# A change to a kernel

A Trainium2 kernel in raw Bass. Each change is traced through the code before it is run; then its result is given, and at the end why.

## The inputs

The reference program's inputs, by name, type and shape:

~~~text
L0_attn_x: float32 [16, 256, 128]
L0_attn_w_qkv: float32 [384, 128]
L0_attn_b_qkv: float32 [384]
L0_attn_w_o: float32 [128, 128]
L0_attn_b_o: float32 [128]
L0_ffn_Wqkv: float32 [384, 128]
L0_ffn_bqkv: float32 [384]
L0_ffn_Wo: float32 [128, 128]
L0_ffn_bo: float32 [128]
L0_ffn_g1: float32 [128]
L0_ffn_be1: float32 [128]
L0_ffn_g2: float32 [128]
L0_ffn_be2: float32 [128]
L0_ffn_Wg: float32 [8, 128]
L0_ffn_W1: float32 [8, 128, 512]
L0_ffn_b1: float32 [8, 512]
L0_ffn_W2: float32 [8, 512, 128]
L0_ffn_b2: float32 [8, 128]
~~~

## The kernel

This version passes the check below. Parts that the changes do not touch are left out, as marked.

~~~python
from contextlib import ExitStack
import concourse.bass as bass
from concourse import mybir
F32 = mybir.dt.float32
BF16 = mybir.dt.bfloat16
I32 = mybir.dt.int32
ALU = mybir.AluOpType
ACT = mybir.ActivationFunctionType
AX = mybir.AxisListType
P = 128
B1, L1 = 16, 256
H1, C1 = 16, 8
SCALE1 = 1.0 / float(P) ** 0.5
EPS = 1e-5
NT = B1 * L1 // P
# ... lines 16 to 18 left out
LAST = B1 - 1
# ... lines 20 to 22 left out
def first_layer(nc, x, w_qkv, b_qkv, w_o, b_o, ident, identh, minus_half, xs, out, kept, loads2, loaded2):
    with ExitStack() as ctx:
        def sb(name, shape, dt=F32):
            return ctx.enter_context(nc.sbuf_tensor(name, shape, dt))
        def pb(name, shape, dt=F32):
            return ctx.enter_context(nc.psum_tensor(name, shape, dt))
        def sem(name):
            return ctx.enter_context(nc.semaphore(name))
# ... lines 31 to 40 left out
        x_all = sb("x_all", [P, NT, P])
# ... lines 42 to 59 left out
        on = sb("on", [P, 2, P])
# ... lines 61 to 71 left out
        S = {n: sem(n) for n in names}
# ... lines 73 to 108 left out
        def _(pe):
            T = nc.tensor
            def begin(*name):
                bank, before = turns[name]
                pe.wait_ge(S[f"free{bank}"], before)
                return bank
            bank = begin("w")
            pe.wait_ge(S["consts"], 2)
# ... lines 117 to 166 left out
            def scores(b, h):
# ... lines 168 to 171 left out
                elif h < 5:
                    pe.wait_ge(S["a_free"], 16 * B1)
# ... lines 174 to 279 left out
        def _(dve):
# ... lines 281 to 292 left out
            def keys_in(b):
                bank, before = turns[("k", b)]
                dve.wait_ge(S[f"full{bank}"], before + 1)
# ... lines 296 to 300 left out
                dve.wait_ge(S[f"free{bank}"], before + 1)
                dve.sem_inc(S["k_ok"])
            def residual(b):
                bank, before = turns[("out", b)]
                dve.wait_ge(S[f"full{bank}"], before + 1)
                dve.wait_ge(S["xnb_ok"], b + 1)
                dve.wait_ge(S["x1_ok"], b)
                V.tensor_tensor(out=r1[:, :, :], in0=misc[bank][:, 0:2 * P].rearrange("p (c d) -> p c d", c=2),
                                in1=xnb_all[:, 2 * b:2 * b + 2, :], op=ALU.add).then_inc(S[f"free{bank}"], 1)
            def residual_stats(b):
                bank, before = turns[("out", b)]
                dve.wait_ge(S[f"free{bank}"], before + 1)
                ln_stats(1, b, r1, mv_r)
            def maxima(b, n):
                h = n ^ 2
                dve.wait_ge(S["a_full"], 16 * b + n + 1)
                if n % 8 == 0 and b >= 2:
                    bank, before = turns[("max", b - 2, n // 8)]
                    dve.wait_ge(S[f"full{bank}"], before + 1)
                V.tensor_reduce(nmax[:, b % 2, :, h], psA[:, n % 2, :].rearrange("p (c m) -> p c m", c=2),
                                AX.X, ALU.max, negate=True).then_inc(S["a_free"], 1)
            def normalise(b, hf):
# ... lines 323 to 325 left out
                bank, before = turns[("tokens", b, hf)]
                dve.wait_ge(S[f"full{bank}"], before + 1)
# ... lines 328 to 330 left out
                V.tensor_tensor(out=on[:, :, hf * 64:(hf + 1) * 64].rearrange("p c (k e) -> p c k e", e=C1),
                                in0=o[:, :, :, 0:C1],
                                in1=rden[:, :, :].unsqueeze(3).broadcast_to([P, 2, 8, C1]),
                                op=ALU.mult).then_inc(S[f"free{bank}"], 1)
# ... lines 335 to 369 left out
            dve.wait_ge(S["consts"], 2)
            V.tensor_reduce(same32[:, :], ident[:, :].rearrange("p (g r) -> p r g", r=32), AX.X,
                            ALU.add).then_inc(S["m_step"], 1)
            dve.wait_ge(S["m_step"], 1)
            V.tensor_reduce(rows_of[:, :], same32[:, 0:24].rearrange("p (i c) -> p i c", c=C1), AX.X,
                            ALU.add).then_inc(S["m_step"], 1)
            dve.wait_ge(S["m_step"], 2)
            V.tensor_tensor(rows_of[:, :], rows_of[:, :], same32[:, 24:27], ALU.add).then_inc(S["m_step"], 1)
# ... lines 378 to 390 left out
        def _(act):
            A = nc.scalar
            def ready(*name):
                bank, before = turns[name]
                act.wait_ge(S[f"full{bank}"], before + 1)
                return bank
            def turned_x(b):
# ... lines 398 to 401 left out
                A.activation(xnT[:, b % 2, :], misc[bank][:, 0:L1], ACT.Copy).then_inc(S[f"free{bank}"], 1)
# ... lines 403 to 411 left out
            def values_in(b):
                bank = ready("v", b)
                act.wait_ge(S["av_done"], count(4 * (b - SLOTS + 1)))
                A.activation(v32[:, b % SLOTS, :, :, 0:C1],
                             misc[bank][:, 0:2 * P].rearrange("p (a h c) -> p a h c", a=2, c=C1),
                             ACT.Copy).then_inc(S[f"free{bank}"], 1)
                _, before = turns[("v", b)]
                act.wait_ge(S[f"free{bank}"], before + 1)
                act.sem_inc(S["v_ok"])
            def max_rows(b, hf):
                act.wait_ge(S[f"mrow{hf}"], 32 * b)
                bank = ready("max", b, hf)
                A.activation(mT[:, hf, :], misc[bank][0:HALF, 0:L1], ACT.Copy).then_inc(S[f"free{bank}"], 1)
            def out_rows(b, hf):
# ... lines 426 to 428 left out
                A.activation(osb[:, hf, :], psO[:, :], ACT.Copy).then_inc(S["o_ev"], 1)
# ... lines 430 to 435 left out
            def iteration(i):
                here, next_, done = fits(i, 0), fits(i, 1), fits(i, -1)
                for g in range(8):
# ... lines 439 to 455 left out
                    if g == 7 and done:
# ... lines 457 to 459 left out
                        A.activation(onT[:, :], misc[bank][:, 0:L1], ACT.Identity, bias=bv_col[:, :]
# ... lines 461 to 465 left out
                turned_x(b)
                queries_in(b)
                if b == 0:
                    act.wait_ge(S["v_zero"], 2)
                values_in(b)
            act.wait_ge(S["ld_v"], 32)
            max_rows(0, 0)
            for i in range(LAST + 3):
                iteration(i)
        @block.gpsimd
        def _(pool):
            G = nc.gpsimd
            G.memset(ident[:, :], 0.0).then_inc(S["consts"], 1)
            G.memset(brow[:, :, :, :], 0.0).then_inc(S["brow0"], 1)
            pool.wait_ge(S["consts"], 1)
            G.affine_select(out=ident[:, :], in_=ident[:, :], compare_op=ALU.not_equal, fill=1.0, base=0,
                            pattern=[[-1, P]], channel_multiplier=1).then_inc(S["consts"], 1)
            pool.wait_ge(S["brow0"], 1)
# ... lines 484 to 487 left out
            G.memset(minus_half[:, :], -0.5).then_inc(S["consts"], 1)
            G.memset(wqk[:, :, :, :], 0.0).then_inc(S["w_zero"], 1)
            pool.wait_ge(S["consts"], 3)
            def ln_scale(kind, b, mv):
                step = f"ln{kind}_step"
                pool.wait_ge(S[f"aggr{kind}"], b + 1)
                G.tensor_scalar(ve[kind][:, :], mv[:, :, 1], EPS, None, ALU.add).then_inc(S[step], 1)
                G.tensor_scalar(nm[kind][:, :], mv[:, :, 0], -1.0, None, ALU.mult).then_inc(S[step], 1)
# ... lines 496 to 498 left out
            def norm_x(b):
                pool.wait_ge(S["xn_ok"], b)
                ln_scale(0, b, mv_x[:, 2 * b:2 * b + 2, :])
                if b >= 2:
                    bank, before = turns[("xT", b - 2)]
                    pool.wait_ge(S[f"full{bank}"], before + 1)
                for c in range(2):
                    last = G.tensor_scalar(xn[:, b % 2, c, :], x_all[:, 2 * b + c, :], nm[0][:, c:c + 1],
                                           rs[0][:, c:c + 1], ALU.add, ALU.mult)
                last.then_inc(S["xn_ok"], 1)
            def add_bo(b):
                pool.wait_ge(S["xn_ok"], b + 1)
                G.tensor_tensor(xnb_all[:, 2 * b:2 * b + 2, :], xn[:, b % 2, :, :],
                                bo_row[:, :].unsqueeze(1).broadcast_to([P, 2, P]), ALU.add).then_inc(S["xnb_ok"], 1)
            def spread(b):
                pool.wait_ge(S["k_ok"], b + 1)
                pool.wait_ge(S["b_full"], count(16 * (b - SLOTS + 1)))
                G.tensor_tensor(km[:, b % SLOTS, :, :],
                                kraw[:, b % SLOTS, 0, :].unsqueeze(1).broadcast_to([P, 3, L1]),
                                rows_of[:, :].unsqueeze(2).broadcast_to([P, 3, L1]), ALU.mult).then_inc(S["km_ok"], 1)
            def add_attention(b):
# ... lines 520 to 525 left out
                G.tensor_tensor(x_all[:, 2 * b:2 * b + 2, :], nr[:, :, :], x_all[:, 2 * b:2 * b + 2, :],
                                ALU.add).then_inc(S["x1_ok"], 1)
# ... lines 528 to 551 left out
        def _(sp):
# ... lines 553 to 556 left out
            def max_rows(b, hf):
                bank, before = turns[("max", b, hf)]
                sp.wait_ge(S[f"free{bank}"], before + 1)
# ... lines 560 to 563 left out
            def x1_over(b):
                sp.wait_ge(S["x1_ok"], b + 1)
                sp.dma_start(xs[(L1 // 32) * b:(L1 // 32) * (b + 1), :, :].rearrange("p j d -> p (j d)"),
                             x_all[:, 2 * b:2 * b + 2, :].rearrange("p c d -> p (c d)")).then_inc(S["stored"], 16)
            def x1_out(b):
                sp.dma_start(out[b * L1:(b + 1) * L1, :].rearrange("(p c) d -> p c d", p=P),
                             x_all[:, 2 * b:2 * b + 2, :]).then_inc(kept, 16)
            def iteration(i):
                if fits(i, 0):
                    max_rows(i, 1)
                if fits(i, -3):
                    x1_over(i - 3)
                    x1_out(i - 3)
# ... lines 577 to 580 left out
            sp.wait_ge(S["brow0"], 1)
            for k in range(2):
                whole = b_qkv[k * P:(k + 1) * P].rearrange("(o i g c) -> o i g c", o=1, g=4, c=C1)
                to = brow[:, k, :, :].rearrange("p t (g r) -> p t g r", r=32)
                for i in range(3):
                    sp.dma_start(to[:, 0, :, i * C1:(i + 1) * C1], whole[:, i, :, :]).then_inc(S["ld_b"], 16)
                sp.dma_start(to[:, 1, :, 0:C1], whole[:, 3, :, :]).then_inc(S["ld_b"], 16)
            load_x(2)
            sp.dma_start(bv_col[:, :], b_qkv[2 * P:3 * P].rearrange("(p o) -> p o", o=1),
                         allow_slow_non_contiguous=True).then_inc(S["ld_v"], 16)
            sp.dma_start(bo_row[:, :], b_o.partition_broadcast(P)).then_inc(S["ld_v"], 16)
            load_x(3)
            for to, source in loads2:
                sp.dma_start(to, source, allow_slow_non_contiguous=True).then_inc(loaded2, 16)
            max_rows(0, 0)
            for i in range(LAST + 3):
                iteration(i)
# ... lines 598 to 604 stand in the diff
NSTEP = NT // 2
NE, DF = 8, 512
NS = (B1 * L1 + NE * (P - 1)) // P
REGION = NT * P + P
LAST_ROW = NE * REGION + (NS - NT) * P
YROW = P + 16
NPAD = NE + NS - NT
CHUNK = 8
# ... lines 613 to 625 left out
def second_attention(nc, parameters, loaded2, loads2, ident, identh, minus_half, xs, y_all, logits, w, loaded, loads,
                     y_sorted, slots, slot_i, base, sorting, sent):
    u_nat, wg_nat, u_col, rows = parameters
    with ExitStack() as ctx:
        def sb(name, shape, dt=F32):
            return ctx.enter_context(nc.sbuf_tensor(name, shape, dt))
        def pb(name):
            return ctx.enter_context(nc.psum_tensor(name, [P, 512], F32))
        uT = sb("uT", [P, 4, P])
        wgT = sb("wgT", [P, NE])
        zeros = sb("zeros", [P, NPAD, YROW])
        before = sb("before", [P, P])
        every = sb("every", [P, P])
        pref = sb("pref", [P, NE])
# ... lines 640 to 643 left out
        run = [sb(f"run{k}", [P, CHUNK // 2 + CHUNK, NE]) for k in range(2)]
# ... lines 645 to 658 left out
        same = sb("same", [P, 8])
        mask = sb("mask", [P, P], BF16)
# ... lines 661 to 667 left out
        qT2 = sb("qT2", [P, 2, H2, L1])
# ... lines 669 to 683 left out
        psS = [pb("psS0"), pb("psS1")]
        psP = [pb("psP0"), pb("psP1")]
        names = ["passed", "wT_full", "wT_ok", "same_ok", "zeros_ok", "zeroed", "consts", "sorting", "mine_ok",
                 "sums_full", "slots_ok", "pads_ok", "padded", "tail", "start_ok", "owner_ok", "rows_ok", "back_ok",
                 "q_zero", "mask_ok", "xst", "xagg", "xstep", "xrs_ok", "xn2_ok", "xnb2_ok", "xy_full", "xy_read",
                 "qk_full", "q_ok", "k_ok", "vo_full", "v2_ok", "r2_ok", "s_full", "m_step", "max_ok", "p_ok",
                 "rd_ok", "pn_ok", "pt_full", "pt_ok", "al_full", "att_ok", "lg_ok", "yst", "yagg", "ystep",
                 "yln_step", "y_ok", "y_kept", "ids_ok", "biases", "b1_full", "b2_full"]
        S = {n: ctx.enter_context(nc.semaphore("l2_" + n)) for n in names}
        def has(t, lag):
            return not isinstance(t, int) or 0 <= t - lag < NSTEP
        def pipeline(iteration):
            def run(eng):
# ... lines 697 to 703 left out
            return run
        def late(t):
            return isinstance(t, int) and t >= NSTEP
        block = ctx.enter_context(nc.Block())
        @block.tensor
        def _(pe):
            T = nc.tensor
            pe.wait_ge(loaded2, 16 * len(loads2))
            for k in range(4):
                last = T.transpose(psS[0][:, k * P:(k + 1) * P], u_nat[:, k, :], ident[:, :])
# ... lines 714 to 720 stand in the diff
                pe.wait_ge(S["q_ok"], NSTEP)
                pe.wait_ge(S["k_ok"], NSTEP)
                pe.wait_ge(S["slots_ok"], k)
                flat = mine[:, :, :].rearrange("p j e -> p (j e)")
                T.matmul(psQK[:, 0:CHUNK * NE], before[:, :], flat, start=True, stop=True)
                T.matmul(psQK[:, CHUNK * NE:2 * CHUNK * NE], every[:, :], flat, start=True,
                         stop=True).then_inc(S["sums_full"], 1)
            def iteration(t, m):
                if has(t, 1):
# ... lines 730 to 732 left out
                    for k in range(2):
                        last = T.matmul(psQK[:, k * L1:(k + 1) * L1], uT[:, k, :], xy[:, (m - 1) % 2, 0:L1],
                                        start=True, stop=True)
                    last.then_inc(S["qk_full"], 1)
                if has(t, 1) or has(t, 5):
                    pe.wait_ge(S["v2_ok"], count(min(t - 1, NSTEP) if isinstance(t, int) else t - 1))
                    pe.wait_ge(S["r2_ok"], count(t - 5))
                    if has(t, 1):
                        for c in range(2):
                            last = T.matmul(psVO[:, c * P:(c + 1) * P], xy[:, (m - 1) % 2, c * P:(c + 1) * P],
                                            uT[:, 2, :], start=True, stop=True)
                    if has(t, 5):
                        pe.wait_ge(S["att_ok"], count(t - 4))
                        for c in range(2):
                            last = T.matmul(psVO[:, (2 + c) * P:(3 + c) * P], attT[:, c * P:(c + 1) * P],
                                            uT[:, 3, :], start=True, stop=True)
# ... lines 749 to 754 stand in the diff
                        pe.wait_ge(S["p_ok"], count(8 * (i - 1) + 4 * c + 4))
                        for h in range(H2):
                            at = psS[c][:, h * P:(h + 1) * P]
                            T.matmul(at, identh[:, :], mask[:, :], start=True, stop=False)
                            last = T.matmul(at, qT2[:, n, h, c * P:(c + 1) * P],
                                            kT2[:, n, c * P:(c + 1) * P], start=False, stop=True)
                        last.then_inc(S["s_full"], 1)
                if has(t, 0) or has(t, 7):
                    pe.wait_ge(S["xy_read"], count(t))
                    if has(t, 0):
                        pe.wait_ge(S["xn2_ok"], count(t + 1))
                        for c in range(2):
                            last = T.transpose(psXY[:, c * P:(c + 1) * P], x2n[:, m % 2, c, :], ident[:, :])
                    if has(t, 7):
                        pe.wait_ge(S["y_ok"], count(t - 6))
                        for c in range(2):
                            last = T.transpose(psXY[:, (2 + c) * P:(3 + c) * P], yout[:, (m - 7) % 2, c, :],
                                               ident[:, :])
                    last.then_inc(S["xy_full"], 1)
                if has(t, 4) or has(t, 8):
                    pe.wait_ge(S["att_ok"], count(min(t - 4, NSTEP) if isinstance(t, int) else t - 4))
# ... lines 776 to 785 left out
                    if has(t, 8):
                        pe.wait_ge(S["xy_read"], count(t))
                        for c in range(2):
                            last = T.matmul(psAL[:, L1 + NE * c:L1 + NE * (c + 1)],
                                            xy[:, (m - 1) % 2, (2 + c) * P:(3 + c) * P], wgT[:, :], start=True,
                                            stop=True)
                    last.then_inc(S["al_full"], 1)
                if has(t, 3):
                    i = t - 3
                    for c in range(2):
                        pe.wait_ge(S["pn_ok"], count(2 * i + c + 1))
                        pe.wait_ge(S["pt_ok"], count(2 * (i - 1) + c + 1))
                        for h in range(H2):
                            last = T.transpose(psP[c][:, h * P:(h + 1) * P], prob[:, (m - 3) % 2, c, h, :],
                                               ident[:, :])
                        last.then_inc(S["pt_full"], 1)
                if isinstance(t, int) and t in SORT_AT:
                    sums(SORT_AT[t])
                if isinstance(t, int) and t == BIAS_AT:
                    pe.wait_ge(loaded, 16 * len(loads))
                    pe.wait_ge(S["p_ok"], 8 * NSTEP)
                    T.transpose(psS[0][:, 0:NE * DF // P], w["b1n"][:, :], ident[0:NE * DF // P, 0:NE * DF // P]
                                ).then_inc(S["b1_full"], 1)
                    pe.wait_ge(S["biases"], 2)
                    for e in range(NE):
                        to = psS[e // 4][0:1, (e % 4) * P:(e % 4 + 1) * P]
                        for f in range(DF // P):
                            last = T.matmul(to, w["b1T"][:, e * 4 + f:e * 4 + f + 1], w["w2"][:, f, e * P:(e + 1) * P],
                                            start=(f == 0), stop=(f == DF // P - 1))
                    last.then_inc(S["b2_full"], 1)
            pipeline(iteration)(pe)
            sums(NT // CHUNK - 1)
# ... lines 818 to 833 stand in the diff
                    V.bn_stats(st_x[:, c, :], xs_flat[:, bass.ds(i * L1 + c * P, P)]).then_inc(S["xst"], 1)
                for c in range(2):
                    dve.wait_ge(S["xst"], count(2 * i + c + 1))
                    dve.sem_inc(S["passed"])
                    last = V.bn_aggr(mv_x[:, c, :], st_x[:, c, :])
                last.then_inc(S["xagg"], 1)
            def apply_x(i, n):
# ... lines 841 to 843 left out
                for c in range(2):
                    last = V.tensor_scalar(x2n[:, n, c, :], xs_flat[:, bass.ds(i * L1 + c * P, P)],
                                           nm_x[:, c:c + 1], rs_x[:, c:c + 1], ALU.add, ALU.mult)
                last.then_inc(S["xn2_ok"], 1)
            def maxima(i, c):
                dve.wait_ge(S["s_full"], count(2 * i + c + 1))
                V.tensor_reduce(nmax2[:, c, :], psS[c][:, :].rearrange("p (h k) -> p h k", h=H2), AX.X,
# ... lines 851 to 853 left out
                V.tensor_scalar(nbias[:, c, :], nmax2[:, c, :], SCALE2, None,
                                ALU.mult).then_inc(S["max_ok"], 1)
            Z = CHUNK // 2
            SORT_STEPS = 13
            def mark(k):
                mine_of = logits[:, k * CHUNK:(k + 1) * CHUNK, :]
                n = SORT_STEPS * k
                dve.wait_ge(S["lg_ok"], (k + 1) * CHUNK // 2)
                dve.wait_ge(S["consts"], 2)
                V.tensor_reduce(best[:, :], mine_of, AX.X, ALU.max).then_inc(S["sorting"], 1)
# ... lines 864 to 871 left out
                V.tensor_reduce(best[:, :], ranked[:, :, :], AX.X, ALU.max).then_inc(S["sorting"], 1)
# ... lines 873 to 876 left out
            def find(k):
                n = SORT_STEPS * k + 4
                dve.wait_ge(S["sums_full"], k + 1)
                V.tensor_copy(run[0][:, Z:, :].rearrange("p j e -> p (j e)"),
                              psQK[:, CHUNK * NE:2 * CHUNK * NE]).then_inc(S["sorting"], 1)
                dve.wait_ge(S["sorting"], n + 1)
                for step in range(3):
                    a, b = run[step % 2], run[1 - step % 2]
                    V.tensor_tensor(b[:, Z:, :], a[:, Z:, :], a[:, Z - 2 ** step:Z + CHUNK - 2 ** step, :],
                                    ALU.add).then_inc(S["sorting"], 1)
                    dve.wait_ge(S["sorting"], n + 2 + step)
                V.tensor_tensor(place[:, :, :], psQK[:, 0:CHUNK * NE].rearrange("p (j e) -> p j e", e=NE),
                                run[1][:, Z - 1:Z - 1 + CHUNK, :], ALU.add).then_inc(S["sorting"], 1)
                dve.wait_ge(S["sorting"], n + 5)
                V.tensor_tensor(place[:, :, :], place[:, :, :],
                                base[:, :].unsqueeze(1).broadcast_to([P, CHUNK, NE]), ALU.add
                                ).then_inc(S["sorting"], 1)
                dve.wait_ge(S["sorting"], n + 6)
                V.tensor_tensor(base[:, :], base[:, :], run[1][:, Z + CHUNK - 1, :], ALU.add
                                ).then_inc(S["sorting"], 1)
                V.tensor_tensor(place[:, :, :], place[:, :, :], mine[:, :, :], ALU.mult
                                ).then_inc(S["sorting"], 1)
                dve.wait_ge(S["sorting"], n + 8)
                these = slice(k * CHUNK, (k + 1) * CHUNK)
                V.tensor_reduce(slots[:, these], place[:, :, :], AX.X, ALU.add).then_inc(S["sorting"], 1)
                dve.wait_ge(S["sorting"], n + 9)
                V.tensor_copy(slot_i[:, these], slots[:, these]).then_inc(S["slots_ok"], 1)
            def finish_y(i, n, t):
                dve.wait_ge(S["yln_step"], 3 * i + 2)
                V.tensor_tensor(yg[:, :, :], yn[:, :, :], rows[:, 1:2, :].broadcast_to([P, 2, P]),
                                ALU.mult).then_inc(S["yln_step"], 1)
                dve.wait_ge(S["yln_step"], 3 * i + 3)
                dve.wait_ge(S["xy_full"], t)
                dve.wait_ge(S["y_kept"], count(i - 1))
                V.tensor_tensor(yout[:, n, :, :], yg[:, :, :], rows[:, 2:3, :].broadcast_to([P, 2, P]),
                                ALU.add).then_inc(S["y_ok"], 1)
            def iteration(t, m):
                if isinstance(t, int) and t in SORT_AT:
# ... lines 915 to 920 stand in the diff
                    V.tensor_scalar(kT2[:, (m - 1) % 2, :], psQK[:, L1:2 * L1], u_col[:, 1:2], None,
                                    ALU.add).then_inc(S["k_ok"], 1)
                if has(t, 0):
                    apply_x(t, m % 2)
                if has(t, 3):
                    i, n = t - 3, (m - 3) % 2
                    for c in range(2):
# ... lines 928 to 931 left out
                        V.tensor_tensor(out=prob[:, n, c, :, :], in0=prob[:, n, c, :, :],
                                        in1=rden2[:, c, :].unsqueeze(2).broadcast_to([P, H2, P]),
                                        op=ALU.mult).then_inc(S["pn_ok"], 1)
# ... lines 935 to 938 left out
                if has(t, 7):
# ... lines 940 to 942 left out
                    V.tensor_copy(y_all[:, bass.ds(i * 2, 2), 0:P], yout[:, n, :, :]).then_inc(S["y_kept"], 1)
                if late(t) and has(t, 6):
                    finish_y(t - 6, m % 2, t)
                if has(t, 5):
# ... lines 947 to 952 left out
                    V.tensor_tensor(out=r2[:, n, :, :], in0=psVO[:, L1:2 * L1].rearrange("p (c d) -> p c d", c=2),
                                    in1=y_all[:, bass.ds(i * 2, 2), 0:P], op=ALU.add).then_inc(S["r2_ok"], 1)
# ... lines 955 to 971 left out
                if isinstance(t, int) and t == BIAS_AT + 1:
                    dve.wait_ge(S["b2_full"], 1)
                    dve.wait_ge(S["ids_ok"], 3)
                    for k in range(2):
                        V.tensor_tensor(w["b2p"][0:1, k * 512:(k + 1) * 512], psS[k][0:1, :],
                                        w["b2r"][0:1, k * 512:(k + 1) * 512], ALU.add).then_inc(S["biases"], 1)
# ... lines 978 to 980 left out
            dve.wait_ge(S["slots_ok"], NT // CHUNK)
            done = SORT_STEPS * (NT // CHUNK)
            dve.wait_ge(S["sorting"], done)
            V.tensor_copy(pad_i[:, :], base[:, :]).then_inc(S["pads_ok"], 1)
# ... lines 985 to 993 left out
            V.tensor_scalar(full[:, :], number[:, 0:NT], float(P), None, ALU.mult)
            step(V.tensor_tensor(total[:, :], base[:, :], start[:, :], ALU.subtract))
            step(V.tensor_tensor(more[:, :, :], total[:, :].unsqueeze(2).broadcast_to([P, NE, NT]),
                                 full[:, :].unsqueeze(1).broadcast_to([P, NE, NT]), ALU.is_gt))
            step(V.tensor_reduce(ends[0][:, Y:], more[:, :, :], AX.X, ALU.add))
            V.tensor_scalar(hop[:, :], ends[0][:, Y:], -float(P), float(REGION), ALU.mult, ALU.add)
            for k in range(3):
                a, b = ends[k % 2], ends[1 - k % 2]
                step(V.tensor_tensor(b[:, Y:], a[:, Y:], a[:, Y - 2 ** k:Y + NE - 2 ** k], ALU.add))
            end = ends[1]
            step(V.tensor_tensor(past[:, :, :], end[:, Y:].unsqueeze(1).broadcast_to([P, NS, NE]),
                                 number[:, 0:NS].unsqueeze(2).broadcast_to([P, NS, NE]), ALU.is_le))
            step(V.tensor_tensor(hops[:, :, :], past[:, :, :], hop[:, :].unsqueeze(1).broadcast_to([P, NS, NE]),
                                 ALU.mult))
            step(V.tensor_reduce(row[:, :], hops[:, :, :], AX.X, ALU.add))
            step(V.scalar_tensor_tensor(out=row[:, :], in0=number[:, 0:NS], scalar=float(P), in1=row[:, :],
                                        op0=ALU.mult, op1=ALU.add))
            V.tensor_copy(row_i[:, :], row[:, :]).then_inc(S["rows_ok"], 1)
            step(V.tensor_reduce(owner[:, :], past[:, :, :], AX.X, ALU.add))
            step(V.tensor_scalar(owner[:, :], owner[:, :], float(NE - 1), None, ALU.min))
            V.tensor_scalar(w1_i[:, :], owner[:, :], float(DF), None, ALU.mult).then_inc(S["owner_ok"], 1)
            V.tensor_scalar(w2_i[:, :], owner[:, :], float(P), None, ALU.mult).then_inc(S["owner_ok"], 1)
            V.tensor_scalar(b1_i[:, :], owner[:, :], float(DF // P), None, ALU.mult).then_inc(S["owner_ok"], 1)
        @block.scalar
# ... lines 1018 to 1024 stand in the diff
                for h in range(H2):
                    A.activation(prob[:, n, c, h, :], psS[c][:, h * P:(h + 1) * P], ACT.Exp,
                                 bias=nbias[:, c, h:h + 1], scale=SCALE2,
# ... lines 1028 to 1033 stand in the diff
                    for h in range(H2):
                        mine = slice(C2 * h, C2 * h + C2)
                        last = A.activation(qT2[mine, (m - 1) % 2, h, :], psQK[mine, 0:L1], ACT.Identity,
                                            bias=u_col[mine, 0:1])
                    last.then_inc(S["q_ok"], 1)
                if has(t, 4):
                    i = t - 4
                    for c in range(2):
                        act.wait_ge(S["pt_full"], count(2 * i + c + 1))
                        act.wait_ge(S["al_full"], count(i))
                        A.activation(probT[:, c, :], psP[c][:, :], ACT.Copy).then_inc(S["pt_ok"], 1)
                if has(t, 0) or has(t, 7):
                    act.wait_ge(S["xy_full"], count(t + 1))
                    act.wait_ge(S["vo_full"], count(min(t - 1, NSTEP) if isinstance(t, int) else t - 1))
                    act.wait_ge(S["al_full"], count(t - 4))
                    lo, hi = (0 if has(t, 0) else L1), (2 * L1 if has(t, 7) else L1)
                    A.activation(xy[:, m % 2, lo:hi], psXY[:, lo:hi], ACT.Copy).then_inc(S["xy_read"], 1)
                if has(t, 1):
                    act.wait_ge(S["vo_full"], count(t))
                    act.wait_ge(S["al_full"], count(t - 4))
                    A.activation(v2[:, (m - 1) % 4, :, :].rearrange("p c d -> p (c d)"), psVO[:, 0:L1],
                                 ACT.Copy).then_inc(S["v2_ok"], 1)
                if has(t, 2):
                    exponentials(t - 2, m % 2, 0)
                if has(t, 4):
                    act.wait_ge(S["al_full"], count(t - 3))
                    act.wait_ge(S["vo_full"], count(t))
                    A.activation(attT[:, :], psAL[:, 0:L1], ACT.Identity, bias=u_col[:, 2:3]
                                 ).then_inc(S["att_ok"], 1)
                if has(t, 2):
                    exponentials(t - 2, m % 2, 1)
                if isinstance(t, int) and t == BIAS_AT:
                    act.wait_ge(S["b1_full"], 1)
                    A.activation(w["b1T"][:, :], psS[0][:, 0:NE * DF // P], ACT.Copy).then_inc(S["biases"], 1)
                    A.activation(w["nb1T"][:, :], psS[0][:, 0:NE * DF // P], ACT.Copy, scale=-1.0
                                 ).then_inc(S["biases"], 1)
            pipeline(iteration)(act)
# ... lines 1071 to 1099 stand in the diff
                G.tensor_scalar(ve[:, :], mv[:, :, 1], EPS, None, ALU.add).then_inc(S[step], 1)
                G.tensor_scalar(nm[:, :], mv[:, :, 0], -1.0, None, ALU.mult).then_inc(S[step], 1)
                pool.wait_ge(S[step], count(2 * i + 2))
                return G.tensor_tensor(rs[:, :], ve[:, :], minus_half[:, :], ALU.pow)
            def ready_x(i, n):
                scale_of("xagg", "xstep", i, mv_x, ve_x, nm_x, rs_x).then_inc(S["xrs_ok"], 1)
            def add_bo(i, n):
                pool.wait_ge(S["xn2_ok"], count(i + 1))
                G.tensor_tensor(y_all[:, bass.ds(i * 2, 2), 0:P], x2n[:, n, :, :],
                                rows[:, 0:1, :].broadcast_to([P, 2, P]), ALU.add).then_inc(S["xnb2_ok"], 1)
            def send(k, first):
                pool.wait_ge(S["slots_ok"], k + 1)
                pool.wait_ge(S["y_kept"], (k + 1) * CHUNK // 2)
                for j in range(k * CHUNK + first, k * CHUNK + first + 4):
                    G.indirect_dma_start(y_sorted, bass.IndirectOffsetOnAxis(slot_i[:, j:j + 1], 0), y_all[:, j, :],
                                         None).then_inc(sent, 16)
            def finish_y(i, n, t):
                pool.wait_ge(S["yln_step"], 3 * i + 2)
                G.tensor_tensor(yg[:, :, :], yn[:, :, :], rows[:, 1:2, :].broadcast_to([P, 2, P]),
                                ALU.mult).then_inc(S["yln_step"], 1)
                pool.wait_ge(S["yln_step"], 3 * i + 3)
                pool.wait_ge(S["xy_full"], t)
                pool.wait_ge(S["y_kept"], count(i - 1))
                G.tensor_tensor(yout[:, n, :, :], yg[:, :, :], rows[:, 2:3, :].broadcast_to([P, 2, P]),
                                ALU.add).then_inc(S["y_ok"], 1)
# ... lines 1125 to 1132 stand in the diff
                    for e in range(NE):
                        last = G.memset(start[:, e:e + 1], float(e * REGION))
                    last.then_inc(S["start_ok"], 1)
                if has(t, 6):
                    i, n = t - 6, m % 2
                    if late(t):
                        pool.wait_ge(S["yln_step"], 3 * i)
# ... lines 1140 to 1142 left out
                    for c in range(2):
                        last = G.tensor_scalar(yn[:, c, :], r2[:, n, c, :], nm_y[:, c:c + 1], rs_y[:, c:c + 1],
                                               ALU.add, ALU.mult)
# ... lines 1146 to 1148 left out
                if isinstance(t, int) and t in SEND_AT:
                    send(*SEND_AT[t])
            pipeline(iteration)(pool)
            send(NT // CHUNK - 1, 0)
            send(NT // CHUNK - 1, 4)
        @block.sync
        def _(sp):
            for to, source in loads:
                sp.dma_start(to, source, allow_slow_non_contiguous=True).then_inc(loaded, 16)
            sp.wait_ge(S["zeros_ok"], 1)
            sp.dma_start(y_sorted[NE * REGION:LAST_ROW, :].rearrange("(p n) d -> p (n d)", p=P),
                         zeros[:, NE:, :].rearrange("p n d -> p (n d)")).then_inc(S["zeroed"], 16)
            sp.wait_ge(S["pads_ok"], 1)
            for e in range(NE):
                r = sp.value_load(pad_i[0:1, e:e + 1], min_val=0, max_val=LAST_ROW - P)
                sp.dma_start(y_sorted[bass.ds(r, P), :], zeros[:, e, :]).then_inc(S["padded"], 16)
            sp.wait_ge(S["zeroed"], 16)
            sp.wait_ge(S["padded"], 16 * NE)
NF = DF // P
RING = 24
# ... lines 1169 to 1184 left out
def experts(nc, w, ident, kept, sorting, sent, y_sorted, out):
    with ExitStack() as ctx:
        def sb(name, shape, dt=F32):
            return ctx.enter_context(nc.sbuf_tensor(name, shape, dt))
        def pb(name):
            return [ctx.enter_context(nc.psum_tensor(f"{name}{k}", [P, 512], F32)) for k in range(2)]
# ... lines 1191 to 1209 left out
        S = {n: ctx.enter_context(nc.semaphore("ex_" + n)) for n in names}
# ... lines 1211 to 1226 left out
        def _(pe):
            T = nc.tensor
            def turn(t):
# ... lines 1230 to 1232 left out
                T.transpose(psT[t % 2][:, 0:P], ys[:, t % RING, 0:P], ident[:, :]).then_inc(S["t_full"], 1)
# ... lines 1234 to 1265 left out
        def _(dve):
# ... lines 1267 to 1275 left out
            def summed(g):
# ... lines 1277 to 1280 left out
                V.tensor_tensor(z0[:, g % 2, 0:n, :], psO[g % 2][:, 0:n * P].rearrange("p (k d) -> p k d", d=P),
                                ys[:, FIRST[g] % RING:FIRST[g] % RING + n, 0:P], ALU.add).then_inc(S["z0_ok"], 1)
# ... lines 1283 to 1336 left out
        def _(act):
            A = nc.scalar
            def fetch(t):
# ... lines 1340 to 1342 left out
                A.activation(own[:, t % 3, :], w["w1"][:, bass.ds(e, DF)], ACT.Copy).then_inc(S["own_ok"], 1)
            def turned(t):
# ... lines 1345 to 1347 left out
                A.activation(yT[:, t % 3, :], psT[t % 2][:, 0:P], ACT.Copy).then_inc(S["yT_ok"], 1)
            def deviation(kind, g):
                n = SIZES[g]
                act.wait_ge(S["consts"], 1)
# ... lines 1352 to 1382 left out
        def _(pool):
            G = nc.gpsimd
            G.memset(eps[:, :], EPS).then_inc(S["consts"], 1)
# ... lines 1386 to 1390 left out
            pool.wait_ge(kept, 16 * B1)
# ... lines 1392 to 1395 left out
        def _(sp):
            sp.wait_ge(sent, 16 * NT)
            for t in range(NS):
                r = sp.value_load(row_i[0:1, t:t + 1], min_val=0, max_val=LAST_ROW - P)
                if t >= RING:
                    before = t - RING
                    sp.wait_ge(S[f"put{before % WRING}"], 16 * (before // WRING + 1))
                sp.dma_start(ys[:, t % RING, :], y_sorted[bass.ds(r, P), :]).then_inc(S[f"ys{t % RING}"], 16)
            for r in range(WRING):
                sp.wait_ge(S[f"put{r}"], 16 * len(range(r, NS, WRING)))
def build_program(nc, a, out):
    with ExitStack() as ctx:
        ident = ctx.enter_context(nc.sbuf_tensor("ident", [P, P], F32))
# ... lines 1409 to 1412 left out
        kept = ctx.enter_context(nc.semaphore("kept"))
# ... lines 1414 to 1418 left out
        y_all = ctx.enter_context(nc.sbuf_tensor("y_all", [P, NT, YROW], F32))
# ... lines 1420 to 1422 left out
        base = ctx.enter_context(nc.sbuf_tensor("base", [P, NE], F32))
# ... lines 1424 to 1451 left out
~~~

## The check

Each version is built for the chip and then run in the instruction-level simulator with its race detector on. The run must end, and the outputs must be finite and agree with the reference within bounds. A version can fail by a data race, a semaphore race, a deadlock, NaN or inf, wrong values, a read of memory that it has not written, or a refusal by the build. The simulator fills memory that was never written with NaN and refuses most reads of bytes that still belong to an earlier tile.

## Change 1, to the kernel above

~~~diff
--- before.py
+++ after.py
@@ -598,7 +598,6 @@
             x1_over(LAST)
             x1_out(LAST)
             sp.wait_ge(S["stored"], 16 * B1)
-            sp.wait_ge(kept, 16 * B1)
 H2, C2 = 4, 32
 S2 = B1
 SCALE2 = 1.0 / float(C2) ** 0.5
@@ -714,7 +713,6 @@
             last = T.transpose(psS[1][:, 0:NE], wg_nat[:, :], ident[0:NE, 0:NE])
             last.then_inc(S["wT_full"], 1)
             pe.wait_ge(S["wT_ok"], 2)
-            pe.wait_ge(S["mask_ok"], 1)
             def sums(k):
                 pe.wait_ge(S["consts"], 2)
                 pe.wait_ge(S["mine_ok"], k + 1)
@@ -749,6 +747,7 @@
                     last.then_inc(S["vo_full"], 1)
                 if has(t, 2):
                     i, n = t - 2, (m - 2) % 2
+                    pe.wait_ge(S["mask_ok"], 1)
                     pe.wait_ge(S["q_ok"], count(i + 1))
                     pe.wait_ge(S["k_ok"], count(i + 1))
                     for c in range(2):
@@ -818,16 +817,14 @@
         @block.vector
         def _(dve):
             V = nc.vector
-            V.tensor_reduce(same[:, :], ident[:, :].rearrange("p (s r) -> p r s", r=8), AX.X,
-                            ALU.add).then_inc(S["same_ok"], 1)
-            dve.wait_ge(S["same_ok"], 1)
-            V.tensor_scalar(mask[:, :].rearrange("p (s r) -> p s r", r=8),
-                            same[:, :].unsqueeze(1).broadcast_to([P, S2, 8]), -1.0, 1e30, ALU.add,
-                            ALU.mult).then_inc(S["mask_ok"], 1)
-            dve.wait_ge(S["wT_full"], 1)
-            V.tensor_copy(uT[:, :, :].rearrange("p k d -> p (k d)"), psS[0][:, :]).then_inc(S["wT_ok"], 1)
-            V.tensor_copy(wgT[:, :], psS[1][:, 0:NE]).then_inc(S["wT_ok"], 1)
             dve.wait_ge(loaded2, 16 * len(loads2))
+            def make_mask():
+                V.tensor_reduce(same[:, :], ident[:, :].rearrange("p (s r) -> p r s", r=8), AX.X,
+                                ALU.add).then_inc(S["same_ok"], 1)
+                dve.wait_ge(S["same_ok"], 1)
+                V.tensor_scalar(mask[:, :].rearrange("p (s r) -> p s r", r=8),
+                                same[:, :].unsqueeze(1).broadcast_to([P, S2, 8]), -1.0, 1e30, ALU.add,
+                                ALU.mult).then_inc(S["mask_ok"], 1)
             def norm_x(i, n):
                 dve.wait_ge(S["xn2_ok"], count(i))
                 for c in range(2):
@@ -915,6 +912,8 @@
                     mark(SORT_AT[t])
                 if has(t, 0):
                     norm_x(t, m % 2)
+                if isinstance(t, int) and t == 0:
+                    make_mask()
                 if has(t, 1):
                     dve.wait_ge(S["qk_full"], count(t))
                     dve.wait_ge(S["s_full"], count(2 * (t - 1) - 2))
@@ -1018,7 +1017,9 @@
         def _(act):
             A = nc.scalar
             act.wait_ge(loaded2, 16 * len(loads2))
-            act.wait_ge(S["q_zero"], 1)
+            act.wait_ge(S["wT_full"], 1)
+            A.activation(uT[:, :, :].rearrange("p k d -> p (k d)"), psS[0][:, :], ACT.Copy).then_inc(S["wT_ok"], 1)
+            A.activation(wgT[:, :], psS[1][:, 0:NE], ACT.Copy).then_inc(S["wT_ok"], 1)
             def exponentials(i, n, c):
                 act.wait_ge(S["max_ok"], count(2 * i + c + 1))
                 act.wait_ge(S["pt_full"], count(2 * (i - 2) + c + 1))
@@ -1028,6 +1029,7 @@
                                  accum_out=den[:, n, c, h:h + 1]).then_inc(S["p_ok"], 1)
             def iteration(t, m):
                 if has(t, 1):
+                    act.wait_ge(S["q_zero"], 1)
                     act.wait_ge(S["qk_full"], count(t))
                     act.wait_ge(S["s_full"], count(2 * (t - 1) - 2))
                     act.wait_ge(S["k_ok"], count(t))
@@ -1071,29 +1073,31 @@
         @block.gpsimd
         def _(pool):
             G = nc.gpsimd
-            G.memset(zeros[:, :, :], 0.0).then_inc(S["ids_ok"], 1)
-            pool.wait_ge(S["ids_ok"], 1)
-            G.iota(zeros[:, :, P:P + 1].bitcast(I32), [[1, NPAD]], base=B1 * L1, channel_multiplier=NPAD
-                   ).then_inc(S["zeros_ok"], 1)
-            G.memset(y_all[:, :, P:], 0.0)
-            G.memset(w["b2p"][:, :], 0.0)
-            G.memset(w["top"][:, :], 0.0).then_inc(S["ids_ok"], 1)
-            pool.wait_ge(S["ids_ok"], 2)
-            G.memset(w["top"][0:1, :], 1.0).then_inc(S["ids_ok"], 1)
-            G.iota(y_all[:, :, P:P + 1].bitcast(I32), [[1, NT]], base=0, channel_multiplier=NT
-                   ).then_inc(S["ids_ok"], 1)
-            pool.wait_ge(S["ids_ok"], 4)
-            for e in range(NE):
-                G.memset(pref[:, e:e + 1], float(NE - e))
-                G.memset(base[:, e:e + 1], float(e * REGION))
-            for k in range(2):
-                G.memset(run[k][:, 0:CHUNK // 2, :], 0.0)
-            G.memset(every[:, :], 1.0).then_inc(S["consts"], 1)
-            pool.wait_ge(S["consts"], 1)
-            G.affine_select(out=before[:, :], in_=every[:, :], compare_op=ALU.is_gt, fill=0.0, base=0,
-                            pattern=[[1, P]], channel_multiplier=-1).then_inc(S["consts"], 1)
-            G.memset(qT2[:, :, :, :], 0.0).then_inc(S["q_zero"], 1)
             pool.wait_ge(loaded2, 16 * len(loads2))
+            def blank_rows():
+                G.memset(zeros[:, :, :], 0.0).then_inc(S["ids_ok"], 1)
+                pool.wait_ge(S["ids_ok"], 1)
+                G.iota(zeros[:, :, P:P + 1].bitcast(I32), [[1, NPAD]], base=B1 * L1, channel_multiplier=NPAD
+                       ).then_inc(S["zeros_ok"], 1)
+            def token_numbers():
+                G.memset(y_all[:, :, P:], 0.0)
+                G.memset(w["b2p"][:, :], 0.0)
+                G.memset(w["top"][:, :], 0.0).then_inc(S["ids_ok"], 1)
+                pool.wait_ge(S["ids_ok"], 2)
+                G.memset(w["top"][0:1, :], 1.0).then_inc(S["ids_ok"], 1)
+                G.iota(y_all[:, :, P:P + 1].bitcast(I32), [[1, NT]], base=0, channel_multiplier=NT
+                       ).then_inc(S["ids_ok"], 1)
+                pool.wait_ge(S["ids_ok"], 4)
+            def sort_constants():
+                for e in range(NE):
+                    G.memset(pref[:, e:e + 1], float(NE - e))
+                    G.memset(base[:, e:e + 1], float(e * REGION))
+                for k in range(2):
+                    G.memset(run[k][:, 0:CHUNK // 2, :], 0.0)
+                G.memset(every[:, :], 1.0).then_inc(S["consts"], 1)
+                pool.wait_ge(S["consts"], 1)
+                G.affine_select(out=before[:, :], in_=every[:, :], compare_op=ALU.is_gt, fill=0.0, base=0,
+                                pattern=[[1, P]], channel_multiplier=-1).then_inc(S["consts"], 1)
             def scale_of(agg, step, i, mv, ve, nm, rs):
                 pool.wait_ge(S[agg], count(i + 1))
                 pool.sem_inc(S["passed"])
@@ -1125,8 +1129,12 @@
             def iteration(t, m):
                 if has(t, 0):
                     ready_x(t, m % 2)
+                if isinstance(t, int) and t == 0:
+                    G.memset(qT2[:, :, :, :], 0.0).then_inc(S["q_zero"], 1)
                 if has(t, 0):
                     add_bo(t, m % 2)
+                if isinstance(t, int) and 1 <= t <= 3:
+                    (blank_rows, token_numbers, sort_constants)[t - 1]()
                 if isinstance(t, int) and t == 17:
                     for k in range(40):
                         G.memset(number[:, k:k + 1], float(k))
~~~

### Trace

1. The hunks in order.
 - Sync, end of `first_layer`: removes `sp.wait_ge(kept, 16 * B1)`.
 - PE start: `mask_ok` wait removed, and re-added under `has(t, 2)`.
 - Vector start: mask building becomes `make_mask()`; the `uT`/`wgT` copies leave Vector with the `wT_full` wait.
 - Vector iteration: `make_mask()` at `t == 0`.
 - Scalar start: `q_zero` wait replaced by a `wT_full` wait and two copies from `psS[0]`, `psS[1]`.
 - Scalar iteration: `q_zero` wait under `has(t, 1)`.
 - GpSimd start: constants become `blank_rows`, `token_numbers`, `sort_constants`; the `qT2` memset leaves.
 - GpSimd iteration: `qT2` memset at `t == 0`, the three functions at `t` = 1, 2, 3.

2. `kept`: which accesses did the wait cover? `x1_out(b)` issues `sp.dma_start(out[...], x_all[:, 2 * b:2 * b + 2, :]).then_inc(kept, 16)`. It runs 16 times, so 16 * 16 = 256 means every one has finished reading `x_all` and writing `out`. The other wait in print is `pool.wait_ge(kept, 16 * B1)` in `experts`, two stages later. The `out` side therefore still has a wait before the GpSimd work that follows it there. The SBUF source side needs its own check.

3. Does the remaining `sp.wait_ge(S["stored"], 16 * B1)` cover that read? `stored` is raised by `x1_over`, a different DMA. For b = 15 the order is `x1_over(LAST)`, `x1_out(LAST)`, then the wait. `stored` reaching 256 says the 16 copies into `xs` landed and nothing about `x1_out(15)`, issued after them. Issue order on one queue does not help: the Trainium skill's DMA page states that completion is not FIFO per issuing engine and that the author's ordering is the completion semaphore. An end-of-block join of the engines does not help by itself either, because DMA engines run independently of the sequencer that issued them.

4. Who owns the bytes after that? `x_all = sb("x_all", [P, NT, P])` is entered on `first_layer`'s own `ExitStack`. It is 32 * 128 * 4 = 16384 bytes per partition, and it is released when the function returns. Contrast `y_all`, which outlives its stage and is entered in `build_program`. `second_attention` then enters a new stack with `uT` (4 * 128 * 4 = 2048), `wgT` (32), `zeros`, `before`, `every`, and so on. NS = 5112 // 128 = 39, so NPAD = 8 + 39 - 32 = 15 and `zeros` is 15 * 144 * 4 = 8640 bytes. `qT2` adds 2 * 4 * 256 * 4 = 8192. These alone exceed 16 KiB. Lines 31 to 40, ahead of `x_all`, and many second-stage tensors are left out, so exact addresses cannot be formed. `x_all` is nevertheless near the start of the first list, and scoped allocations are reused from there, so overlap is very likely.

5. Does any second-stage writer reach a `kept` wait first? Scalar writes `uT` after `loaded2` and `wT_full`. GpSimd writes `qT2` at t = 0 and `zeros` at t = 1 after `loaded2`. Vector writes `mv_x`, `same`, `mask` and `x2n`. `loaded2` counts weight loads; it was issued before `max_rows(0, 0)` and says nothing of `x1_out`. None of these waits refers to `kept`. Moving the memsets later adds time but no ordering edge. The DMA read of `x_all` and the writes into reused bytes are unordered. This is a data race.

6. Mask: can PE read `mask` early? Its read is `T.matmul(at, identh[:, :], mask[:, :], ...)` under `has(t, 2)`, and the new `pe.wait_ge(S["mask_ok"], 1)` precedes it in the same branch. `make_mask` runs at Vector's t = 0, after `norm_x(0)` and before `apply_x(0)`. PE's t = 0 work needs `xn2_ok`, which that Vector sequence still reaches: `make_mask` waits only on its own `same_ok`. There is no cycle. The wait repeated at later trips is already met, since the semaphore stays at 1.

7. `uT` and `wgT` on Scalar: are the operands legal and ordered? Scalar may read PSUM and write SBUF. PE transposes into `psS[0]` four times, then `psS[1]`, and raises `wT_full` on the last; matmuls finish in program order, so one increment covers both banks. PE stops at `pe.wait_ge(S["wT_ok"], 2)`, met by exactly the two activations. No PE write can meet Scalar's reads in either bank, and the first use of `uT` lies after that wait. Vector no longer touches these banks at the start, so no third party remains. This closes at `wT_ok`.

8. `q_zero`: at t = 1 Scalar writes 32-partition slices of `qT2`, `qT2[mine, (m - 1) % 2, h, :]`. The wait now stands at the top of `has(t, 1)`, before those writes. GpSimd's memset follows `ready_x(0)`, which needs `xagg` from Vector's t = 0 and nothing from Scalar. `add_bo(0)` comes after and needs `xn2_ok`, also Vector's. No ring forms.

9. GpSimd counts: `blank_rows` takes `ids_ok` to 1, and `token_numbers` to 2, 3, 4 with its waits at 2 and 4. Those are the former values in the former order. `zeros_ok` is raised after the `zeros` iota, and Sync's DMA waits for it. `sort_constants` takes `consts` to 1, then 2; `mark` and `sums` wait for 2. The memsets of `base`, `pref` and `run` precede the second increment on the same engine. `mark(0)` also needs `lg_ok` at 4, so t = 3 is early enough.

10. `token_numbers` now runs while tokens flow. It writes `y_all[:, :, P:]`, columns 128 to 143, while `add_bo` and `y_kept` use `0:P`; the bytes are disjoint. Every `send` follows on GpSimd after `pool.wait_ge(S["ids_ok"], 4)`, so the row numbers are in place. The `w["b2p"]` memset at t = 2 precedes the Vector write at `BIAS_AT + 1`, which waits `ids_ok` at 3. That value is reached after the earlier memsets.

11. Could `t` fail to be an integer for 0 to 3? The body of `pipeline` is left out. `has` answers true for every lag when `t` is not an integer, and lags go up to 8, so early trips have to be unrolled integers for that to be sound. No suspicion remains.

12. Weighing: the startup moves are guarded by `mask_ok`, `wT_ok`, `q_zero`, `ids_ok` and `consts`. The removed `kept` wait was the only printed edge between `x1_out`'s reads of `x_all` and the reuse of that memory in `second_attention`. The forecast is a data race on `x_all`'s bytes, first met by an early second-stage write. The remaining doubt is the unseen placement of tensors.

Verdict before the run: it fails with a data race (chance of passing: 24 in 100).

### Result

The version failed with a data race.

~~~text
RaceCondition: Single-core race (core 0)
WRITE(y_all) without proper synchronization with prior op READ(x_all) that updates kept to 16, but this WRITE only waited on kept >= 0. The prior op is SDMA packets on HWDGE queue of SP (qSPDynamicHW) engines 0,1,2,3,4,5,6,7,8,9,10,11,12,13,14,15 (#40 on engine 0).
Prior Instruction I-5627 :  SP DMACopy out=[dt.float32@out_set:[[256, 128], [1, 256]]] in=[dt.float32@x_all_set:[[4096, 128], [1, 256]]] queue=qSPDynamicHW mode=Copy oob_is_err=True cce_op=AluOpType.bypass single_packet=False ant_dge_precooked=True  update:S[kept]+=16
Current Instruction I-8446 :  PL Memset out=[dt.float32@y_all_set+128:[[4608, 128], [144, 32], [1, 16]]] mode=Const constant=0 
~~~

## Trying a fix

Steps 2 to 5 found this fault: I-5627 is the `x1_out` read whose increment takes `kept` to 16. The overlapping writer I-8446 is the `y_all[:, :, P:]` memset in `token_numbers`. `second_attention` does not receive `kept`, so Sync must wait for it before the stage ends.

~~~diff
--- before.py
+++ after.py
@@ -599,4 +599,5 @@
             x1_out(LAST)
             sp.wait_ge(S["stored"], 16 * B1)
+            sp.wait_ge(kept, 16 * B1)
 H2, C2 = 4, 32
 S2 = B1
~~~

Sync again holds the end of `first_layer` until all 16 `x1_out` reads have landed, at 256, so every later writer into the released bytes is ordered, `y_all` and any other tensor alike. No space or new count is added, and every awaited DMA is already issued. The moved setup keeps its guards. The remaining risk is a second fault in the moved blocks, hidden so far, perhaps through the left-out body of `pipeline`; it looks small. Chance of passing: 90 in 100.

The patched version passed the check.

The run confirms that the restored wait at 256 is enough for the check; the patched version was not run on a chip. It cures the fault and gives up one part of the change: the overlap of the last `x1_out` copies with the second stage. "Sync must wait" is too strong: `kept` is a parameter of `first_layer`, so another engine there could hold the wait. The moved setup passed only as a whole.

## Why change 1 failed

The deciding rule is in the Trainium skill's DMA page: completion is not FIFO per issuing engine, and the ordering a kernel author has is the completion semaphore. Before the change, Sync's wait for all 16 `x1_out` copies protected the bytes of `x_all`. How it bound GpSimd is not printed; likely through the block's end.

A chip has no such ordering either, but whether a read is still in flight at t = 2 is not run.

The trace in hindsight. The forecast was right. Steps 3 to 5 decided it: `stored` counts another DMA, `x_all` is released, and no wait printed in the second stage refers to `kept`.

Step 4 offered `uT`, `wgT`, `zeros` and `qT2` as likely overlaps (2048 + 32 + 8640 + 8192 = 18912 bytes, more than 16384) and set `y_all` apart. The write reported is to `y_all`, which step 10 examined only against its own columns. Step 5's list of early writers left it out, and the message names none of the four tensors that step 4 offered. Step 3 followed block 15, whose `x1_out` is issued after every copy that `stored` counts. The reported read is likely that of block 0, the first to raise `kept`, and later `x1_over` copies follow it. Within one ring a later packet's write comes after an earlier packet's read, but nothing is ordered across engines. The destination of `x1_over` has 8 as its slowest dimension, so by the rule on the same skill page it likely runs on at most 8 engines, while the reported read is spread over 16. `stored` then says nothing of the part read by the others.

The overlap in step 4 rested on left-out allocation lines. The first result settles that `x_all`'s bytes are reused. Step 11 rested on the unseen body of `pipeline`; the patched version passed with the moved setup in place.

To carry over. When a change drops a wait on a DMA's completion semaphore, check whether another wait covers that DMA's reads and writes. For a read, test every later writer of its source bytes; for a write, test every later access to its destination bytes. Where a buffer's scope ends, include every tensor that may reuse its bytes, also those of an outer scope.
